# A change to a kernel

A Trainium2 kernel in raw Bass. Each change is traced through the code before it is run; then its result is given, and at the end why.

## The inputs

From the reference program:

~~~python
kernel_name = 'mk_seq_postln_d1_jaxref_r4_38a46f'
~~~

The reference program's inputs, by name, type and shape:

~~~text
L0_attn_hidden_states: float32 [2, 2048, 256]
L0_attn_Wq: float32 [256, 1024]
L0_attn_Wk: float32 [256, 128]
L0_attn_Wv: float32 [256, 128]
L0_attn_Wo: float32 [512, 256]
L0_ffn_fast_b: float32 [16, 16]
L0_ffn_w_fc: float32 [1024, 256]
L0_ffn_w_proj: float32 [256, 1024]
L0_ffn_u: float32 [1024, 16]
L0_ffn_v: float32 [16, 256]
L0_ffn_gate: float32 []
~~~

## The kernel

This version passes the check below. Parts that the changes do not touch are left out, as marked.

~~~python
from contextlib import ExitStack
import numpy as np
import concourse.bass as bass
from concourse import mybir
F32 = mybir.dt.float32
F32R = mybir.dt.float32r
ALU = mybir.AluOpType
ACT = mybir.ActivationFunctionType
AX_X = mybir.AxisListType.X
P = 128
BATCH, SEQ, HID = 2, 2048, 256
HEADS, KVH, D = 8, 2, 64
ROT = D // 4
FFN, RANK = 1024, 16
EPS = 1e-5
CHUNK = 512
NCH = SEQ // CHUNK
PAIRS = HEADS // 2
UNITS = NCH * PAIRS
STEPS = SEQ // P
HC = HID // P
KEYCH = SEQ // CHUNK
TILES = CHUNK // P
MAXES = 2 * TILES * KEYCH
# ... lines 25 to 30 stand in the diff
AHEAD = 3
PRIME = 4
def done(n):
    return n + PRIME
def attention_steps(eng, emit):
    for k in range(HEAD):
        emit(0, k)
    with eng.Fori(0, NCH - 1) as c:
        for k in range(HEAD, HEAD + PAIRS * STEPS):
            emit(c, k)
    for k in range(HEAD, PAIRS * STEPS):
        emit(NCH - 1, k)
def first(c, p):
# ... lines 44 to 50 stand in the diff
            return ctx.enter_context(nc.sbuf_tensor(name, shape, dt))
        def ps(name, shape):
            return ctx.enter_context(nc.psum_tensor(name, shape, F32))
        def sem(name):
            return ctx.enter_context(nc.semaphore(name))
        wqg_sb = sb("wqg_sb", [P, HC, 2 * HEADS * D])
        wk_sb = sb("wk_sb", [P, HC, P])
        wv_sb = sb("wv_sb", [P, HC, P])
        wo_sb = sb("wo_sb", [P, PAIRS, HID])
        wfcT = sb("wfcT", [P, HC, FFN])
        wpT = sb("wpT", [P, JT, HID], F32R)
        wp_scale = sb("wp_scale", [P, HID])
        ident = sb("ident", [P, P])
# ... lines 64 to 81 stand in the diff
        max8 = sb("max8", [P, 2 * TILES])
        mrow = sb("mrow", [2 * TILES, P], F32R)
        oge = sb("oge", [P, 3, CHUNK])
        o_sb, g_sb, e_sb = oge[:, 0, :], oge[:, 1, :], oge[:, 2, :]
        stats = sb("stats", [P, TILES, 6])
        mv = sb("mv", [P, TILES, 2])
        var_eps = sb("var_eps", [P, TILES])
# ... lines 89 to 125 stand in the diff
        q_ready = sem("q_ready")
        v_ready = sem("v_ready")
        max_ready = sem("max_ready")
# ... lines 129 to 136 left out
        ffn1_ready = sem("ffn1_ready")
        ffn2_ready = sem("ffn2_ready")
        PE_SEMS = [q_ready, v_ready, max_ready, mt_ready, scores_ready, pv_done, den_ready, gate_ready,
# ... lines 140 to 146 stand in the diff
        attn_copied = sem("attn_copied")
        x1t_copied = sem("x1t_copied")
        relu_done = sem("relu_done")
        std_done = sem("std_done")
        sq_rounded = sem("sq_rounded")
        ACT_SEMS = [q_copied, v_copied, *rounded, probs_ready, gate_copied, o_copied, attn_copied,
# ... lines 153 to 167 left out
        DVE_SEMS = [maxed, max8_done, m_copied, sum_b, den_used, recip_done, ln_chain, res_done, sq_split, y2_summed,
                    y2_done, var_ready, x1_done, post_done]
# ... lines 170 to 204 stand in the diff
            cols = slice(hd * CHUNK, (hd + 1) * CHUNK)
            total, part = acc[:, p % 2, cols], probs[:, k % RING, cols]
            if t == 1:
                eng.wait_ge(probs_ready, done(n + 1))
                eng.wait_ge(den_ready, done(b * UNITS + c * PAIRS + p - 1))
                ops.tensor_tensor(total, probs[:, (k - 1) % RING, cols], part, ALU.add).then_inc(summed, 2)
            elif t > 1:
                eng.wait_ge(probs_ready, done(n + 1))
                eng.wait_ge(summed, done(n))
                ops.tensor_tensor(total, total, part, ALU.add).then_inc(summed, 1)
        block = ctx.enter_context(nc.Block())
        @block.sync
# ... lines 217 to 257 stand in the diff
            def place_max(b, c, p):
                sp.wait_ge(m_copied, done(b * UNITS + c * PAIRS + p + 1))
                sp.dma_start(raw_words(qb[D:D + 1, p % PAIRS, :, :]), raw_words(mrow[:, :])).then_inc(m_placed, 16)
            def step(b):
# ... lines 262 to 290 stand in the diff
                    n = b * NCH + c
                    if c == 0:
                        sp.wait_ge(og_step, done(2 * UNITS * (b + 1)))
                    sp.wait_ge(res_done, done(n * TILES))
                    sp.dma_start(xres, x_tiles[:, n, :, :]).then_inc(xres_loaded, 16)
                load_residual(0)
                with sp.If(b < BATCH - 1):
                    sp.wait_ge(gate_ready, done((b + 1) * UNITS))
                    sp.dma_start(xT_sb[:, :, :], xT_v[:, :, SEQ:2 * SEQ]).then_inc(xT_loaded, 16)
                load_residual(1)
                for c in range(NCH):
                    n = b * NCH + c
                    sp.wait_ge(post_done, done(n + 1))
                    sp.dma_start(out_tiles[:, n, :, :], yout).then_inc(y_stored, 16)
                    if c + 2 < NCH:
                        load_residual(c + 2)
            sp.wait_ge(y_stored, 16 * (BATCH * NCH + 1))
        @block.tensor
# ... lines 309 to 315 stand in the diff
                mm = nc.tensor.matmul(sc[:, j // 2, (j % 2) * HID:(j % 2 + 1) * HID],
                                      uT_sb[:, j * P:(j + 1) * P], bv_sb, start=True, stop=True)
            mm.then_inc(setup_pe, 1)
            pe.wait_ge(setup_dve, 1)
            banks = [mx[:, 0, :], mx[:, 1, :], ob[:, :], misc[:, :]]
            for h in range(HC):
                for j in range(JT):
                    tr = nc.tensor.transpose(banks[2 * h + j // 4][:, (j % 4) * P:(j % 4 + 1) * P],
                                             wfc_w[:, j, h * P:(h + 1) * P], ident[:, :])
            tr.then_inc(setup_pe, 1)
            pe.wait_ge(setup_dve, 2)
            for j in range(JT):
                for h in range(HC):
                    tr = nc.tensor.transpose(sc[:, j // 2, (j % 2) * HID + h * P:(j % 2) * HID + (h + 1) * P],
                                             wp_w[:, h, j * P:(j + 1) * P], ident[:, :])
# ... lines 331 to 337 stand in the diff
            def project(w, col, chunk, semaphore):
                for h in range(HC):
                    mm = nc.tensor.matmul(misc[:, :], w[:, h, col:col + P],
                                          xT_sb[:, h, bass.ds(chunk * CHUNK, CHUNK)],
                                          start=(h == 0), stop=(h == HC - 1))
                mm.then_inc(semaphore, 1)
            def v_group(g, b):
                for i in range(TILES):
                    tile = g * TILES + i
                    for h in range(HC):
                        mm = nc.tensor.matmul(sc[:, g, i * P:(i + 1) * P], xT_sb[:, h, tile * P:(tile + 1) * P],
                                              wv_sb[:, h, :], start=(h == 0), stop=(h == HC - 1))
                mm.then_inc(v_ready, 1)
            def row_max(b, c, p, j):
# ... lines 352 to 359 stand in the diff
                                 start=True, stop=True).then_inc(max_ready, 1)
            def max_transpose(b, c, p):
                pe.wait_ge(max8_done, done(b * UNITS + c * PAIRS + p + 1))
                nc.tensor.transpose(misc[0:2 * TILES, 0:P], max8[:, :], ident[:, :]).then_inc(mt_ready, 1)
            def scores(b, c, k):
                p, t = k // STEPS, k % STEPS
                n = (b * UNITS + c * PAIRS) * STEPS + k
                keys, kv = slice(t * P, (t + 1) * P), p % PAIRS // 2
                if t == 0:
                    pe.wait_ge(m_placed, 16 * (b * UNITS + c * PAIRS + p + 2))
                pe.wait_ge(probs_ready, done(n - 1))
                for hd in range(2):
                    nc.tensor.matmul(sc[:, 2 * (k % 2) + hd, :], ka[:, kv, keys], qa[:, p % PAIRS, hd, :],
                                     start=True, stop=False)
                for hd in range(2):
                    mm = nc.tensor.matmul(sc[:, 2 * (k % 2) + hd, :], kb[0:D + 1, kv, keys],
                                          qb[0:D + 1, p % PAIRS, hd, :], start=False, stop=True)
                mm.then_inc(scores_ready, 1)
            def weighted_v(b, c, k):
# ... lines 379 to 382 left out
                if t == 0:
                    pe.wait_ge(o_copied, done(b * UNITS + c * PAIRS + p))
                for hd in range(2):
                    mm = nc.tensor.matmul(ob[hd * D:(hd + 1) * D, :], v_sb[:, t, kv * D:(kv + 1) * D],
                                          probs[:, k % RING, hd * CHUNK:(hd + 1) * CHUNK],
                                          start=(t == 0), stop=(t == STEPS - 1))
                mm.then_inc(pv_done, 1)
            def denominators(b, c, p):
# ... lines 391 to 393 left out
                for hd in range(2):
                    mm = nc.tensor.matmul(misc[hd * D:(hd + 1) * D, :], ones[:, :],
                                          acc[:, p % 2, hd * CHUNK:(hd + 1) * CHUNK], start=True, stop=True)
                mm.then_inc(den_ready, 1)
            def step(b):
                def emit(c, k):
# ... lines 400 to 422 left out
                    if t == 9:
                        if has_q(c, p):
                            pe.wait_ge(q_copied, done(b * STAGES + c * PAIRS + PRO + p + 1))
# ... lines 426 to 434 left out
            def output_projection(n, c):
                pe.wait_ge(attn_copied, done(n * HC))
                for h in range(HC):
                    for p in range(PAIRS):
                        mm = nc.tensor.matmul(sc[:, h, :], wo_sb[:, p, h * P:(h + 1) * P],
                                              og[:, c * PAIRS + p, :], start=(p == 0), stop=(p == PAIRS - 1))
                    mm.then_inc(attn_ready, 1)
            def output_transposes(n):
                pe.wait_ge(attn_copied, done((n + 1) * HC))
                pe.wait_ge(res_done, done(n * TILES))
# ... lines 445 to 450 left out
            def x1_transposes(n, x1):
                pe.wait_ge(x1_done, done((n + 1) * TILES))
# ... lines 453 to 457 left out
            def ffn_up(n):
                pe.wait_ge(x1t_copied, done((n + 1) * HC))
                for j in range(JT):
                    if j >= 2:
                        pe.wait_ge(relu_done, done(n * JT + j - 1))
                    for h in range(HC):
                        mm = nc.tensor.matmul(mx[:, j % 2, :], wfcT[:, h, j * P:(j + 1) * P], x1T[:, h, :],
                                              start=(h == 0), stop=(h == HC - 1))
                    mm.then_inc(ffn1_ready, 1)
            def ffn_down(n):
                pe.wait_ge(sq_split, done((n + 1) * JT))
                pe.wait_ge(y2_done, done(n * TILES))
                for i in range(TILES):
                    bank = (ob if i < 2 else misc)[:, (i % 2) * HID:(i % 2 + 1) * HID]
                    for j in range(JT):
                        for part in (sq_high, sq_low):
                            mm = nc.tensor.matmul(bank, part[:, j, i * P:(i + 1) * P], wpT[:, j, :],
                                                  start=(j == 0 and part is sq_high),
                                                  stop=(j == JT - 1 and part is sq_low))
                    if i % 2:
                        mm.then_inc(ffn2_ready, 1)
# ... lines 479 to 499 stand in the diff
                max_transpose(b, 0, 0)
                for j in range(4, LEAD):
                    row_max(b, 0, 1, j)
                pe.wait_ge(v_copied, done((b + 1) * TILES))
                scores(b, 0, 0)
                attention_steps(pe, step(b))
                pe.wait_ge(gate_copied, done((b + 1) * UNITS))
# ... lines 507 to 511 left out
                for c in range(NCH):
# ... lines 513 to 516 left out
                    if c + 2 < NCH:
                        if c + 2 == NCH - 1:
                            pe.wait_ge(og_step, done(2 * UNITS * (b + 1)))
# ... lines 520 to 522 left out
        def _(act):
            for s in ACT_SEMS:
                act.sem_inc(s, PRIME)
            act.wait_ge(setup_pe, 1)
            nc.scalar.copy(bv_sb, misc[0:RANK, 0:HID]).then_inc(setup_act, 1)
            act.wait_ge(setup_pe, 3)
            for h in range(HC):
                for q, bank in enumerate(([mx[:, 0, :], mx[:, 1, :]], [ob[:, :], misc[:, :]])[h]):
                    last = nc.scalar.copy(wfcT[:, h, q * CHUNK:(q + 1) * CHUNK], bank)
            last.then_inc(setup_act, 1)
            act.wait_ge(setup_pe, 4)
            for q in range(4):
# ... lines 535 to 550 stand in the diff
                               sc[:, g, :].rearrange("p (a c) -> p a c", a=TILES)).then_inc(v_copied, 1)
            def copy_o(b, c, p):
                unit = b * UNITS + c * PAIRS + p
                act.wait_ge(pv_done, done((unit + 1) * STEPS))
                act.wait_ge(og_step, done(2 * unit))
                nc.scalar.copy(o_sb, ob[:, :]).then_inc(o_copied, 1)
            def step(b):
                def emit(c, k):
                    p, t = k // STEPS, k % STEPS
                    unit = b * UNITS + c * PAIRS + p
                    n = (b * UNITS + c * PAIRS) * STEPS + k
# ... lines 562 to 565 left out
                    nc.scalar.activation(probs[:, k % RING, :].rearrange("p (h n) -> p h n", h=2),
                                         sc[:, 2 * (k % 2):2 * (k % 2) + 2, :], ACT.Exp,
                                         scale=float(D) ** -0.5).then_inc(probs_ready, 1)
# ... lines 569 to 582 stand in the diff
                for h in range(HC):
                    act.wait_ge(attn_ready, done(n * HC + h + 1))
                    nc.scalar.copy(attnT[:, h, :], sc[:, h, :]).then_inc(attn_copied, 1)
# ... lines 586 to 588 left out
            def copy_x1(n):
                act.wait_ge(ffn1_ready, done(n * JT))
                for h in range(HC):
                    act.wait_ge(x1t_ready, done(n * HC + h + 1))
                    nc.scalar.copy(x1T[:, h, :], mx[:, h, :]).then_inc(x1t_copied, 1)
            def relu(n, j):
                act.wait_ge(sq_split, done(n * JT + j + 1 - len(relu_ring)))
                act.wait_ge(ffn1_ready, done(n * JT + j + 1))
                nc.scalar.activation(relu_ring[j % 4], mx[:, j % 2, :], ACT.Relu).then_inc(relu_done, 1)
            def round_square(n, j):
                if j == 0:
                    act.wait_ge(ffn2_ready, done(2 * n))
                act.wait_ge(squared, done(n * JT + j + 1))
# ... lines 602 to 614 stand in the diff
                deviation(2 * b * NCH)
                copy_attention(b * NCH + 1)
# ... lines 617 to 632 left out
        def _(pool):
            for s in POOL_SEMS:
                pool.sem_inc(s, PRIME)
            def gated(b, c, p):
                unit = b * UNITS + c * PAIRS + p
                pool.wait_ge(recip_done, done(PARTS * (unit + 1)))
                nc.gpsimd.tensor_tensor(e_sb, e_sb, g_sb, ALU.mult).then_inc(og_step, 1)
                pool.wait_ge(og_step, done(2 * unit + 1))
                pool.wait_ge(o_copied, done(unit + 1))
                nc.gpsimd.tensor_tensor(og[:, c * PAIRS + p, :], o_sb, e_sb, ALU.mult)\
                  .then_inc(og_step, 1)
            def step(b):
                def emit(c, k):
                    p, t = k // STEPS, k % STEPS
                    add_exponentials(pool, nc.gpsimd, b, c, k, 0, sum_a)
# ... lines 648 to 666 stand in the diff
                    n = b * NCH + c
                    for j in range(JT):
                        pool.wait_ge(relu_done, done(n * JT + j + 1))
                        square = relu_ring[j % 4]
                        nc.gpsimd.tensor_tensor(square, square, square, ALU.mult).then_inc(squared, 1)
        @block.vector
        def _(dve):
# ... lines 674 to 680 stand in the diff
                chain[0] += 1
# ... lines 682 to 688 stand in the diff
            link(nc.vector.tensor_scalar(full[:, JT:JT + HC], full[:, JT:JT + HC], 1.0 / FFN, 1e-5, ALU.mult, ALU.max))
            nc.vector.tensor_scalar(half, full, 0.5, None, ALU.mult)
            link(nc.vector.tensor_scalar(neg, full, -0.5, None, ALU.mult))
            def ternary(dst, w, q):
                times = (full[:, q:q + 1], ALU.mult) if q < JT else (None, ALU.bypass)
                nc.vector.tensor_scalar(dst, w, half[:, q:q + 1], times[0], ALU.is_gt, times[1])
                return nc.vector.tensor_scalar(w, w, neg[:, q:q + 1], times[0], ALU.is_lt, times[1])
            for j in range(JT):
# ... lines 697 to 703 stand in the diff
            dve.wait_ge(setup_pe, 2)
            for j in range(JT):
                last = nc.vector.scalar_tensor_tensor(
                    out=wfc_w[:, j, :], in0=sc[:, j // 2, (j % 2) * HID:(j % 2 + 1) * HID],
                    scalar=gate_sb[:, 0:1], in1=wfc_w[:, j, :], op0=ALU.mult, op1=ALU.add)
            last.then_inc(setup_dve, 1)
            nc.vector.tensor_tensor(wp_w, wp_w, wp_nat, ALU.subtract).then_inc(setup_dve, 1)
            def reduce_max(b, c, p, j):
                unit = b * UNITS + c * PAIRS + p
# ... lines 713 to 730 left out
            def fold_denominator(b, c, p):
# ... lines 732 to 734 left out
                nc.vector.scalar_tensor_tensor(out=e_sb, in0=e_sb, scalar=1.0, in1=misc[:, :],
                                               op0=ALU.add, op1=ALU.mult).then_inc(den_used, 1)
# ... lines 737 to 763 left out
            LN_LINKS = 2 * TILES + 2
            setup_links = chain[0]
            def variances(count, src):
                base = setup_links + count * LN_LINKS
                end = TILES - 1
                nc.vector.bn_stats(stats[:, 0, :], src[:, 0, :]).then_inc(ln_chain, 1)
                for i in range(end):
                    dve.wait_ge(ln_chain, done(base + 2 * i + 1))
                    nc.vector.bn_stats(stats[:, i + 1, :], src[:, i + 1, :]).then_inc(ln_chain, 1)
                    nc.vector.bn_aggr(mv[:, i, :], stats[:, i, :]).then_inc(ln_chain, 1)
                dve.wait_ge(ln_chain, done(base + 2 * end + 1))
                nc.vector.tensor_scalar_add(var_eps[:, 0:end], mv[:, 0:end, 1], EPS).then_inc(ln_chain, 1)
                nc.vector.bn_aggr(mv[:, end, :], stats[:, end, :]).then_inc(ln_chain, 1)
                dve.wait_ge(ln_chain, done(base + 2 * TILES + 1))
                nc.vector.tensor_scalar_add(var_eps[:, end:TILES], mv[:, end:TILES, 1], EPS).then_inc(var_ready, 1)
            def normalise(count, src, dst, signal):
# ... lines 780 to 782 left out
                for i in range(TILES):
                    last = nc.vector.tensor_scalar(dst[:, i, :], src[:, i, :], mv[:, i, 0:1], rstd[:, i:i + 1],
                                                   ALU.subtract, ALU.mult)
                    if signal is not None:
                        last.then_inc(signal, 1)
                return last
            def first_norm(n, c, count):
                dve.wait_ge(xres_loaded, 16 * (n + 1))
                for i in range(TILES):
                    if i % 2 == 0:
                        dve.wait_ge(tr_ready, done(2 * n + i // 2 + 1))
                    nc.vector.tensor_tensor(y1[:, i, :], sc[:, 2 + i // 2, (i % 2) * HID:(i % 2 + 1) * HID],
                                            xres[:, i, :], ALU.add).then_inc(res_done, 1)
                dve.wait_ge(res_done, done((n + 1) * TILES))
                variances(count, y1)
                normalise(count, y1, x1s[c % 2], x1_done)
            def second_sum(n, c, count):
                for i in range(TILES):
# ... lines 801 to 803 left out
                    nc.vector.tensor_tensor(y2[:, i, :], bank, wp_scale[:, :], ALU.mult).then_inc(y2_done, 1)
                for i in range(TILES):
                    dve.wait_ge(y2_done, done(n * TILES + i + 1))
                    last = nc.vector.tensor_tensor(y2[:, i, :], y2[:, i, :], x1s[c % 2][:, i, :], ALU.add)
                last.then_inc(y2_summed, 1)
                dve.wait_ge(y2_summed, done(n + 1))
                variances(count, y2)
            def second_norm(n, count):
                dve.wait_ge(y_stored, 16 * (n + 1))
                normalise(count, y2, yout, None).then_inc(post_done, 1)
            def split_square(n, j):
                dve.wait_ge(sq_rounded, done(n * JT + j + 1))
# ... lines 816 to 825 stand in the diff
                for j in range(LEAD):
# ... lines 827 to 833 stand in the diff
                    reciprocal(b, NCH - 1, PAIRS - 1, q)
                count = 2 * NCH * b
# ... lines 836 to 847 left out
                second_norm((b + 1) * NCH - 1, count + 2 * NCH - 1)
def has_q(c, p):
# ... lines 850 to 877 stand in the diff
    aps = {k: nc.dram_tensor(f"in_{k}", v.shape, mybir.dt.from_np(v.dtype), kind="ExternalInput").ap()
           for k, v in arrays.items()}
    out = nc.dram_tensor("out_y", (BATCH * SEQ, HID), F32, kind="ExternalOutput").ap()
    layer_kernel(nc, out=out, **aps)
    r = _run(nc, [{f"in_{k}": v for k, v in arrays.items()}], core_ids=[0])
    return r.results[0]["out_y"].reshape(BATCH, SEQ, HID)
~~~

## The check

Each version is built for the chip and then run in the instruction-level simulator with its race detector on. The run must end, and the outputs must be finite and agree with the reference within bounds. A version can fail by a data race, a semaphore race, a deadlock, NaN or inf, wrong values, a read of memory that it has not written, or a refusal by the build. The simulator fills memory that was never written with NaN and refuses most reads of bytes that still belong to an earlier tile.

## Change 1, to the kernel above

~~~diff
--- before.py
+++ after.py
@@ -25,6 +25,7 @@
 JT = FFN // P
 STAGES = NCH + UNITS
 RING = 4
+SLOTS = 4
 LEAD = 12
 HEAD = 8
 PARTS = 4
@@ -44,7 +45,7 @@
     return isinstance(c, int) and c == 0 and p == 0
 def exists(c, p, ahead):
     return not (isinstance(c, int) and c == NCH - 1 and p + ahead >= PAIRS)
-def layer_kernel(nc, x, xT, wq, wk, wv, wo, fast_bT, w_fc, w_proj, uT, v_lr, gate, cos_t, sin_t, ident_in, out):
+def layer_kernel(nc, x, xT, wq, wk, wv, wo, fast_bT, w_fc, w_proj, uT, v_lr, gate, tables, ident_in, out):
     ctx = ExitStack()
     with ctx:
         def sb(name, shape, dt=F32):
@@ -64,18 +65,18 @@
         ones = sb("ones", [P, D])
         gate_sb = sb("gate_sb", [P, 1])
         xT_sb = sb("xT_sb", [P, HC, SEQ])
-        ka = sb("ka", [P, KVH, SEQ], F32R)
-        kb = sb("kb", [P, KVH, SEQ], F32R)
+        kab = sb("kab", [P, 2, KVH, SEQ], F32R)
+        ka = kab[:, 0, :, :]
+        kb = kab[:, 1, :, :]
         v_sb = sb("v_sb", [P, STEPS, P])
         qa = sb("qa", [P, PAIRS, 2, CHUNK], F32R)
         qb = sb("qb", [P, PAIRS, 2, CHUNK], F32R)
         og = sb("og", [P, UNITS, CHUNK])
-        cos_sb = sb("cos_sb", [P, 2, CHUNK])
-        sin_sb = sb("sin_sb", [P, 2, CHUNK])
-        raw = sb("raw", [P, 2, CHUNK])
-        rot = sb("rot", [P, 2, CHUNK])
-        high = sb("high", [P, 2, CHUNK], F32R)
-        low = sb("low", [P, 2, CHUNK], F32R)
+        tables_sb = sb("tables_sb", [P, 2, 2, CHUNK])
+        raw_sb = sb("raw_sb", [P, 2, CHUNK])
+        rot_sb = sb("rot_sb", [P, 2, CHUNK])
+        high_sb = sb("high_sb", [P, 2, CHUNK], F32R)
+        low_sb = sb("low_sb", [P, 2, CHUNK], F32R)
         probs = sb("probs", [P, RING, 2 * CHUNK])
         acc = sb("acc", [P, 2, 2 * CHUNK])
         maxp = sb("maxp", [P, 2, MAXES])
@@ -89,37 +90,47 @@
         std = sb("std", [P, TILES])
         rstd = sb("rstd", [P, TILES])
         scales = sb("scales", [P, 3, JT + HC])
+        probs_halves = probs[:, :, :].rearrange("p r (h n) -> p r h n", h=2)
+        acc_halves = acc[:, :, :].rearrange("p r (h n) -> p r h n", h=2)
+        table = [tables_sb[:, i, :, :] for i in range(2)] + [probs_halves[:, i, :, :] for i in range(2)]
+        raw = [raw_sb[:, i, :] for i in range(2)] + [probs_halves[:, 2, i, :] for i in range(2)]
+        rot = [rot_sb[:, i, :] for i in range(2)] + [probs_halves[:, 3, i, :] for i in range(2)]
+        high = [high_sb[:, i, :] for i in range(2)] + [acc_halves[:, i, 0, :].bitcast(F32R) for i in range(2)]
+        low = [low_sb[:, i, :] for i in range(2)] + [acc_halves[:, i, 1, :].bitcast(F32R) for i in range(2)]
         attnT = probs[:, 0, :].rearrange("p (h n) -> p h n", h=HC)
         y1 = probs[:, 1, :].rearrange("p (i c) -> p i c", c=HID)
         x1s = [probs[:, 2 + i, :].rearrange("p (i c) -> p i c", c=HID) for i in range(2)]
-        x1T = low[:, :, :].bitcast(F32)
+        x1T = low_sb[:, :, :].bitcast(F32)
         y2 = oge[:, 0:2, :].rearrange("p a (b c) -> p (a b) c", c=HID)
         xres = acc[:, 0, :].rearrange("p (i c) -> p i c", c=HID)
         yout = acc[:, 1, :].rearrange("p (i c) -> p i c", c=HID)
-        relu_ring = [raw[:, 0, :], raw[:, 1, :], high[:, 0, :].bitcast(F32), high[:, 1, :].bitcast(F32)]
+        relu_ring = [raw[0], raw[1], high[0].bitcast(F32), high[1].bitcast(F32)]
         sq_high = qa[:, :, :, :].rearrange("p a h n -> p (a h) n")
         sq_low = qb[:, :, :, :].rearrange("p a h n -> p (a h) n")
         wfc_nat = og[:, 0:4, :].rearrange("p a (b c) -> p (a b) c", c=HID)
         wfc_w = og[:, 4:8, :].rearrange("p a (b c) -> p (a b) c", c=HID)
         wp_nat = og[:, 8:12, :].rearrange("p (a b) c -> p a (b c)", a=HC)
         wp_w = og[:, 12:16, :].rearrange("p (a b) c -> p a (b c)", a=HC)
-        uT_sb = probs[0:RANK, 0, :]
-        v_lr_sb = probs[0:RANK, 1, 0:HID]
-        fbT_sb = probs[0:RANK, 2, 0:RANK]
-        bv_sb = probs[0:RANK, 3, 0:HID]
+        spare = oge[:, :, :].rearrange("p a n -> p (a n)")
+        uT_sb = spare[0:RANK, 0:FFN]
+        v_lr_sb = spare[0:RANK, FFN:FFN + HID]
+        bv_sb = spare[0:RANK, FFN + HID:FFN + 2 * HID]
+        fbT_sb = maxp[0:RANK, 0, 0:RANK]
         sc = ps("sc", [P, 4, CHUNK])
         mx = ps("mx", [P, 2, CHUNK])
         ob = ps("ob", [P, CHUNK])
         misc = ps("misc", [P, CHUNK])
+        ffn_loaded = sem("ffn_loaded")
         weights_loaded = sem("weights_loaded")
         setup_pe = sem("setup_pe")
         setup_act = sem("setup_act")
         setup_dve = sem("setup_dve")
         ones_set = sem("ones_set")
+        rot_cleared = sem("rot_cleared")
         xT_loaded = sem("xT_loaded")
-        tables_loaded = [sem(f"tables_loaded{i}") for i in range(2)]
-        rot_placed = [sem(f"rot_placed{i}") for i in range(2)]
-        placed = [sem(f"placed{i}") for i in range(2)]
+        tables_loaded = [sem(f"tables_loaded{i}") for i in range(SLOTS)]
+        rot_placed = [sem(f"rot_placed{i}") for i in range(SLOTS)]
+        placed = [sem(f"placed{i}") for i in range(SLOTS)]
         m_placed = sem("m_placed")
         xres_loaded = sem("xres_loaded")
         y_stored = sem("y_stored")
@@ -140,7 +151,7 @@
                    attn_ready, tr_ready, x1t_ready, ffn1_ready, ffn2_ready]
         q_copied = sem("q_copied")
         v_copied = sem("v_copied")
-        rounded = [sem(f"rounded{i}") for i in range(2)]
+        rounded = [sem(f"rounded{i}") for i in range(SLOTS)]
         probs_ready = sem("probs_ready")
         gate_copied = sem("gate_copied")
         o_copied = sem("o_copied")
@@ -170,35 +181,44 @@
         sum_a = sem("sum_a")
         og_step = sem("og_step")
         squared = sem("squared")
-        rope_step = [sem(f"rope_step{i}") for i in range(2)]
-        low_done = [sem(f"low_done{i}") for i in range(2)]
+        rope_step = [sem(f"rope_step{i}") for i in range(SLOTS)]
+        low_done = [sem(f"low_done{i}") for i in range(SLOTS)]
         POOL_SEMS = [sum_a, og_step, squared, *rope_step, *low_done]
         x_tiles = x.rearrange("(n i p) c -> p n i c", p=P, i=TILES)
         out_tiles = out.rearrange("(n i p) c -> p n i c", p=P, i=TILES)
         xT_v = xT.rearrange("(h p) t -> p h t", p=P)
-        def occurrence(b, s_const, c=0):
-            return b * (STAGES // 2) + c * (PAIRS // 2) + s_const // 2
-        FRONT = [("q", 0)] + [("k", n) for n in range(NCH)] + [("q", u) for u in range(1, AHEAD)]
+        FRONT = [("q", 0, 0, "dve"), ("k", 0, 1, "pool"), ("k", 1, 2, "dve"), ("k", 2, 3, "pool"),
+                 ("k", 3, 0, "dve"), ("q", 1, 1, "pool"), ("q", 2, 0, "pool")]
         PRO = len(FRONT)
-        def rope(eng, s_const, b, c=0):
-            par, i = s_const % 2, occurrence(b, s_const, c)
-            eng.wait_ge(rot_placed[par], 64 * (i + 1))
-            eng.wait_ge(tables_loaded[par], 32 * (i + 1))
-            eng.tensor_tensor(raw[:, par, :], raw[:, par, :], cos_sb[:, par, :], ALU.mult)\
-               .then_inc(rope_step[par], 1)
-            eng.tensor_tensor(rot[:, par, :], rot[:, par, :], sin_sb[:, par, :], ALU.mult)\
-               .then_inc(rope_step[par], 1)
-        def rope_add(eng, s_const, b, c=0):
-            par, i = s_const % 2, occurrence(b, s_const, c)
-            eng.wait_ge(rope_step[par], done(3 * i + 2))
-            eng.tensor_tensor(raw[:, par, :], raw[:, par, :], rot[:, par, :], ALU.add)\
-               .then_inc(rope_step[par], 1)
-        def rope_low(eng, s_const, b, c=0):
-            par, i = s_const % 2, occurrence(b, s_const, c)
-            eng.wait_ge(rounded[par], done(i + 1))
-            eng.wait_ge(placed[par], 96 * (i + 1))
-            eng.tensor_tensor(low[:, par, :], raw[:, par, :], high[:, par, :].bitcast(F32), ALU.subtract)\
-               .then_inc(low_done[par], 1)
+        per_batch = [sum(f[2] == slot for f in FRONT) + (UNITS - AHEAD + slot) // 2 * (slot < 2) for slot in range(SLOTS)]
+        def front(s):
+            return FRONT[s][2], sum(f[2] == FRONT[s][2] for f in FRONT[:s])
+        def behind(p, c):
+            slot = (p + 1) % 2
+            return slot, sum(f[2] == slot for f in FRONT) + c * (PAIRS // 2) + p // 2
+        def uses(stage, b):
+            return b * per_batch[stage[0]] + stage[1]
+        def placed_before(stage, b, more=0):
+            slot, local = stage
+            local = local + more
+            k_at = [f[0] for f in FRONT if f[2] == slot].index("k")
+            k_counted = not isinstance(local, int) or local > k_at
+            return 96 + 96 * local - 32 * k_counted + b * (96 * per_batch[slot] - 32)
+        def rope(eng, stage, b):
+            slot, i = stage[0], uses(stage, b)
+            eng.wait_ge(rot_placed[slot], 32 * (i + 1))
+            eng.wait_ge(tables_loaded[slot], 16 * (i + 1))
+            eng.tensor_tensor(raw[slot], raw[slot], table[slot][:, 0, :], ALU.mult).then_inc(rope_step[slot], 1)
+            eng.tensor_tensor(rot[slot], rot[slot], table[slot][:, 1, :], ALU.mult).then_inc(rope_step[slot], 1)
+        def rope_add(eng, stage, b):
+            slot, i = stage[0], uses(stage, b)
+            eng.wait_ge(rope_step[slot], done(3 * i + 2))
+            eng.tensor_tensor(raw[slot], raw[slot], rot[slot], ALU.add).then_inc(rope_step[slot], 1)
+        def rope_low(eng, stage, b):
+            slot, i = stage[0], uses(stage, b)
+            eng.wait_ge(rounded[slot], done(i + 1))
+            eng.wait_ge(placed[slot], placed_before(stage, b))
+            eng.tensor_tensor(low[slot], raw[slot], high[slot].bitcast(F32), ALU.subtract).then_inc(low_done[slot], 1)
         def add_exponentials(eng, ops, b, c, k, hd, summed):
             p, t = k // STEPS, k % STEPS
             n = (b * UNITS + c * PAIRS) * STEPS + k
@@ -217,41 +237,41 @@
         def _(sp):
             sp.sem_inc(m_placed, 16)
             sp.sem_inc(y_stored, 16)
-            for par in range(2):
-                sp.sem_inc(placed[par], 96)
+            for slot in range(SLOTS):
+                sp.sem_inc(placed[slot], 96)
             for dst, src in (
+                    (ident[:, :], ident_in), (gate_sb[:, :], gate), (uT_sb, uT), (v_lr_sb, v_lr), (fbT_sb, fast_bT),
                     (wfc_nat, w_fc.rearrange("(j p) c -> p j c", p=P)),
-                    (wp_nat, w_proj.rearrange("(h p) j -> p h j", p=P)),
-                    (uT_sb, uT), (v_lr_sb, v_lr), (fbT_sb, fast_bT), (gate_sb[:, :], gate), (ident[:, :], ident_in),
+                    (wp_nat, w_proj.rearrange("(h p) j -> p h j", p=P))):
+                sp.dma_start(dst, src).then_inc(ffn_loaded, 16)
+            sp.dma_start(xT_sb[:, :, :], xT_v[:, :, 0:SEQ]).then_inc(xT_loaded, 16)
+            for dst, src in (
                     (wqg_sb[:, :, :], wq.rearrange("(h p) n -> p h n", p=P)),
                     (wk_sb[:, :, :], wk.rearrange("(h p) n -> p h n", p=P)),
                     (wv_sb[:, :, :], wv.rearrange("(h p) n -> p h n", p=P)),
                     (wo_sb[:, :, :], wo.rearrange("(h p) n -> p h n", p=P))):
                 sp.dma_start(dst, src).then_inc(weights_loaded, 16)
-            sp.dma_start(xT_sb[:, :, :], xT_v[:, :, 0:SEQ]).then_inc(xT_loaded, 16)
-            def tables(s_const, b, chunk, c=0):
-                par, i = s_const % 2, occurrence(b, s_const, c)
-                sp.wait_ge(low_done[par], done(i))
-                for dst, src in ((cos_sb, cos_t), (sin_sb, sin_t)):
-                    sp.dma_start(dst[:, par, :], src[:, bass.ds(chunk * CHUNK, CHUNK)])\
-                      .then_inc(tables_loaded[par], 16)
-            def swap_rows(s_const, b, c=0):
-                par, h = s_const % 2, ROT // 2
-                sp.wait_ge(q_copied, done(b * STAGES + c * PAIRS + s_const + 1))
-                for base in (0, D):
-                    for to, frm in ((base, base + h), (base + h, base)):
-                        sp.dma_start(rot[to:to + h, par, :], raw[frm:frm + h, par, :])\
-                          .then_inc(rot_placed[par], 16)
-            def place(s_const, b, targets, c=0):
-                par, i = s_const % 2, occurrence(b, s_const, c)
-                sp.wait_ge(low_done[par], done(i + 1))
+            def load_tables(stage, b, chunk):
+                slot = stage[0]
+                sp.wait_ge(low_done[slot], done(uses(stage, b)))
+                sp.dma_start(table[slot], tables[:, bass.ds(chunk, 1), :, :].rearrange("p a b n -> p (a b) n"))\
+                  .then_inc(tables_loaded[slot], 16)
+            def swap_rows(stage, number, b):
+                slot = stage[0]
+                sp.wait_ge(q_copied, done(b * STAGES + number + 1))
+                for to, frm in ((0, 4), (4, 0)):
+                    sp.dma_start(rot[slot][to::8], raw[slot][frm::8]).then_inc(rot_placed[slot], 16)
+            def place(stage, b, targets):
+                slot = stage[0]
+                sp.wait_ge(low_done[slot], done(uses(stage, b) + 1))
                 for part, hd, dst in targets:
-                    sp.dma_start(raw_words(dst), raw_words(part[hd * D:(hd + 1) * D, par, :]))\
-                      .then_inc(placed[par], 16)
+                    src = raw_words(part[slot][hd * D:(hd + 1) * D])
+                    if len(dst.shape) == 3:
+                        src = src.unsqueeze(1).broadcast_to([D, 2, CHUNK])
+                    sp.dma_start(raw_words(dst), src).then_inc(placed[slot], 16)
             def k_targets(n):
                 keys = slice(n * CHUNK, (n + 1) * CHUNK)
-                return [t for g in range(KVH) for t in (
-                    (high, g, ka[0:D, g, keys]), (low, g, ka[D:P, g, keys]), (high, g, kb[0:D, g, keys]))]
+                return [t for g in range(KVH) for t in ((high, g, kab[0:D, :, g, keys]), (low, g, ka[D:P, g, keys]))]
             def q_targets(slot):
                 return [t for hd in range(2) for t in (
                     (high, hd, qa[0:D, slot, hd, :]), (high, hd, qa[D:P, slot, hd, :]), (low, hd, qb[0:D, slot, hd, :]))]
@@ -262,29 +282,44 @@
                 def emit(c, k):
                     p, t = k // STEPS, k % STEPS
                     unit = b * UNITS + c * PAIRS + p
-                    s_const = NCH + AHEAD + p
                     if t == 2 and has_q(c, p):
-                        tables(s_const, b, c + (p + AHEAD) // PAIRS, c)
+                        load_tables(behind(p, c), b, c + (p + AHEAD) // PAIRS)
                     if t == 6 and has_q(c, p):
-                        swap_rows(s_const, b, c)
+                        swap_rows(behind(p, c), PRO + c * PAIRS + p, b)
                     if t == 14 and has_q(c, p):
-                        place(s_const, b, q_targets((p + AHEAD) % PAIRS), c)
+                        place(behind(p, c), b, q_targets((p + AHEAD) % PAIRS))
                     if t == 13 and exists(c, p, 1):
                         place_max(b, c, p + 1)
                 return emit
             with sp.Fori(0, BATCH) as b:
                 sp.wait_ge(ones_set, 3)
                 sp.wait_ge(post_done, done(b * NCH))
-                chunk_of = [n if what == "k" else 0 for what, n in FRONT]
-                tables(0, b, 0)
-                tables(1, b, 0)
-                swap_rows(0, b)
-                for s, (what, n) in enumerate(FRONT):
-                    if s + 1 < PRO:
-                        swap_rows(s + 1, b)
-                    place(s, b, k_targets(n) if what == "k" else q_targets(n))
-                    if s + 2 < PRO:
-                        tables(s + 2, b, chunk_of[s + 2])
+                def front_tables(s):
+                    load_tables(front(s), b, FRONT[s][1] if FRONT[s][0] == "k" else 0)
+                def front_swap(s):
+                    if FRONT[s][2] >= 2:
+                        sp.wait_ge(rot_cleared, b + 1)
+                    swap_rows(front(s), s, b)
+                def front_place(s):
+                    what, n = FRONT[s][0:2]
+                    place(front(s), b, k_targets(n) if what == "k" else q_targets(n))
+                for s in range(SLOTS):
+                    front_tables(s)
+                for s in range(SLOTS):
+                    front_swap(s)
+                front_place(0)
+                front_tables(4)
+                front_swap(4)
+                front_place(1)
+                front_tables(5)
+                front_place(2)
+                front_swap(5)
+                front_place(3)
+                front_place(4)
+                front_tables(6)
+                front_swap(6)
+                front_place(5)
+                front_place(6)
                 place_max(b, 0, 0)
                 attention_steps(sp, step(b))
                 def load_residual(c):
@@ -309,7 +344,7 @@
         def _(pe):
             for s in PE_SEMS:
                 pe.sem_inc(s, PRIME)
-            pe.wait_ge(weights_loaded, 16 * 11)
+            pe.wait_ge(ffn_loaded, 16 * 7)
             nc.tensor.matmul(misc[0:RANK, 0:HID], fbT_sb, v_lr_sb, start=True, stop=True).then_inc(setup_pe, 1)
             pe.wait_ge(setup_act, 1)
             for j in range(JT):
@@ -331,7 +366,7 @@
             pe.wait_ge(setup_act, 2)
             pe.wait_ge(ones_set, 3)
             for i in range(2):
-                mm = nc.tensor.matmul(misc[i * D:(i + 1) * D, 0:HID], ones[:, :], acc[:, 0, 0:HID],
+                mm = nc.tensor.matmul(misc[i * D:(i + 1) * D, 0:HID], ones[:, :], wp_scale[:, :],
                                       start=True, stop=True)
             mm.then_inc(setup_pe, 1)
             pe.wait_ge(setup_act, 3)
@@ -352,8 +387,8 @@
                 kc, hd, st = j // (2 * TILES), j // TILES % 2, j % TILES
                 unit = b * UNITS + c * PAIRS + p
                 if j == 0 and not first(c, p):
-                    s = NCH + p
-                    pe.wait_ge(placed[s % 2], 96 * (occurrence(b, s, c) + 2))
+                    stage = behind(p - AHEAD, c)
+                    pe.wait_ge(placed[stage[0]], placed_before(stage, b, 1))
                 pe.wait_ge(maxed, done(unit * MAXES + j - 1))
                 nc.tensor.matmul(mx[:, j % 2, :], qa[:, p % PAIRS, hd, st * P:(st + 1) * P],
                                  ka[:, p % PAIRS // 2, kc * CHUNK:(kc + 1) * CHUNK],
@@ -479,21 +514,30 @@
             with pe.Fori(0, BATCH) as b:
                 pe.wait_ge(xT_loaded, 16 * (b + 1))
                 pe.wait_ge(post_done, done(b * NCH))
-                for s, (what, n) in enumerate(FRONT):
+                pe.wait_ge(weights_loaded, 16 * 4)
+                def front_project(s):
+                    what, n = FRONT[s][0:2]
                     pe.wait_ge(q_copied, done(b * STAGES + s))
                     if what == "k":
                         project(wk_sb, 0, n, q_ready)
                     else:
                         project(wqg_sb, n * P, 0, q_ready)
-                    if s in (1, 2, 3, 4):
-                        v_group(s - 1, b)
-                for n in range(KEYCH):
-                    s = FRONT.index(("k", n))
+                def front_maxima(n):
+                    s = [f[0:2] for f in FRONT].index(("k", n))
                     if n == 0:
-                        pe.wait_ge(placed[0], 96 * (occurrence(b, 0) + 2))
-                    pe.wait_ge(placed[s % 2], 96 * (occurrence(b, s) + 2))
+                        pe.wait_ge(placed[0], placed_before(front(0), b, 1))
+                    pe.wait_ge(placed[FRONT[s][2]], placed_before(front(s), b, 1))
                     for j in range(2 * TILES * n, 2 * TILES * (n + 1)):
                         row_max(b, 0, 0, j)
+                front_project(0)
+                for s in range(1, PRO - 2):
+                    front_project(s)
+                    v_group(s - 1, b)
+                front_project(PRO - 2)
+                front_maxima(0)
+                front_project(PRO - 1)
+                for n in range(1, KEYCH):
+                    front_maxima(n)
                 for j in range(4):
                     row_max(b, 0, 1, j)
                 pe.wait_ge(q_copied, done(b * STAGES + PRO))
@@ -535,16 +579,18 @@
                 nc.scalar.copy(wpT[:, 2 * q:2 * q + 2, :], sc[:, q, :].rearrange("p (a c) -> p a c", a=2))
             last = nc.scalar.copy(wp_scale[:, :], misc[:, 0:HID])
             last.then_inc(setup_act, 1)
-            def copy_stage(s_const, b, c=0):
-                par, i = s_const % 2, occurrence(b, s_const, c)
-                act.wait_ge(q_ready, done(b * STAGES + c * PAIRS + s_const + 1))
-                act.wait_ge(low_done[par], done(i))
-                nc.scalar.copy(raw[:, par, :], misc[:, :]).then_inc(q_copied, 1)
-            def round_stage(s_const, b, c=0):
-                par, i = s_const % 2, occurrence(b, s_const, c)
-                act.wait_ge(rope_step[par], done(3 * i + 3))
-                act.wait_ge(placed[par], 96 * (i + 1))
-                nc.scalar.copy(high[:, par, :], raw[:, par, :]).then_inc(rounded[par], 1)
+            def copy_stage(stage, number, b):
+                slot = stage[0]
+                act.wait_ge(q_ready, done(b * STAGES + number + 1))
+                act.wait_ge(low_done[slot], done(uses(stage, b)))
+                nc.scalar.copy(raw[slot], misc[:, :]).then_inc(q_copied, 1)
+            def round_stage(stage, b):
+                slot = stage[0]
+                if slot >= 2:
+                    act.wait_ge(y_stored, 16 * (NCH * b + 1))
+                act.wait_ge(rope_step[slot], done(3 * uses(stage, b) + 3))
+                act.wait_ge(placed[slot], placed_before(stage, b))
+                nc.scalar.copy(high[slot], raw[slot]).then_inc(rounded[slot], 1)
             def copy_v(g, b):
                 act.wait_ge(v_ready, done(b * TILES + g + 1))
                 nc.scalar.copy(v_sb[:, g * TILES:(g + 1) * TILES, :],
@@ -569,14 +615,14 @@
                     if t == 0 and not first(c, p):
                         copy_o(b, c, p - 1)
                     if t == 6 and has_q(c, p):
-                        copy_stage(PRO + p, b, c)
+                        copy_stage(behind(p, c), PRO + c * PAIRS + p, b)
                     if t == 10:
                         act.wait_ge(gate_ready, done(unit + 1))
                         act.wait_ge(og_step, done(2 * unit))
                         nc.scalar.activation(e_sb, misc[:, :], ACT.Exp, scale=-1.0)
                         nc.scalar.copy(g_sb, misc[:, :]).then_inc(gate_copied, 1)
                     if t == 11 and has_q(c, p):
-                        round_stage(PRO + p, b, c)
+                        round_stage(behind(p, c), b)
                 return emit
             def copy_attention(n):
                 act.wait_ge(tr_ready, done(2 * n))
@@ -602,13 +648,21 @@
                 nc.scalar.copy(sq_high[:, j, :], relu_ring[j % 4]).then_inc(sq_rounded, 1)
             with act.Fori(0, BATCH) as b:
                 act.wait_ge(post_done, done(b * NCH))
-                copy_stage(0, b)
-                for s in range(PRO):
-                    if s + 1 < PRO:
-                        copy_stage(s + 1, b)
-                    if 1 <= s + 1 <= TILES:
-                        copy_v(s, b)
-                    round_stage(s, b)
+                copy_stage(front(0), 0, b)
+                copy_stage(front(1), 1, b)
+                copy_v(0, b)
+                for s in range(2, PRO):
+                    if s == 4:
+                        copy_v(TILES - 1 - 1, b)
+                    copy_stage(front(s), s, b)
+                    if s == 2 or s == 4:
+                        copy_v({2: 1, 4: 3}[s], b)
+                    if s < 5:
+                        round_stage(front(s - 2), b)
+                    else:
+                        round_stage(front(s - 2), b)
+                round_stage(front(PRO - 2), b)
+                round_stage(front(PRO - 1), b)
                 attention_steps(act, step(b))
                 copy_o(b, NCH - 1, PAIRS - 1)
                 copy_attention(b * NCH)
@@ -648,19 +702,21 @@
                     if t == 7 and not first(c, p):
                         gated(b, c, p - 1)
                     if t == 8 and has_q(c, p):
-                        rope(nc.gpsimd, PRO + p, b, c)
+                        rope(nc.gpsimd, behind(p, c), b)
                     if t == 9 and has_q(c, p):
-                        rope_add(nc.gpsimd, PRO + p, b, c)
+                        rope_add(nc.gpsimd, behind(p, c), b)
                     if t == 12 and has_q(c, p):
-                        rope_low(nc.gpsimd, PRO + p, b, c)
+                        rope_low(nc.gpsimd, behind(p, c), b)
                 return emit
             with pool.Fori(0, BATCH) as b:
                 pool.wait_ge(post_done, done(b * NCH))
-                for s in range(2, PRO):
-                    rope(nc.gpsimd, s, b)
-                    rope_add(nc.gpsimd, s, b)
-                    rope_low(nc.gpsimd, s, b)
+                nc.gpsimd.memset(probs[:, 3, :], 0.0).then_inc(rot_cleared, 1)
                 pool.wait_ge(y_stored, 16 * (NCH * b + 1))
+                for s in range(PRO):
+                    if FRONT[s][3] == "pool":
+                        rope(nc.gpsimd, front(s), b)
+                        rope_add(nc.gpsimd, front(s), b)
+                        rope_low(nc.gpsimd, front(s), b)
                 attention_steps(pool, step(b))
                 gated(b, NCH - 1, PAIRS - 1)
                 with pool.Fori(0, NCH) as c:
@@ -674,7 +730,7 @@
             for s in DVE_SEMS:
                 dve.sem_inc(s, PRIME)
             nc.vector.memset(kb[D:D + 1, :, :].bitcast(F32), 1.0).then_inc(ones_set, 1)
-            nc.vector.memset(rot[:, :, :], 0.0).then_inc(ones_set, 1)
+            nc.vector.memset(rot_sb[:, :, :], 0.0).then_inc(ones_set, 1)
             nc.vector.memset(ones[:, :], 1.0).then_inc(ones_set, 1)
             chain = [0]
             def link(ins):
@@ -682,7 +738,7 @@
                 ins.then_inc(ln_chain, 1)
                 dve.wait_ge(ln_chain, done(chain[0]))
             full, half, neg = scales[:, 0, :], scales[:, 1, :], scales[:, 2, :]
-            dve.wait_ge(weights_loaded, 16 * 11)
+            dve.wait_ge(ffn_loaded, 16 * 7)
             nc.vector.tensor_reduce(full[:, 0:JT], wfc_nat, AX_X, ALU.add, apply_absolute_value=True)
             link(nc.vector.tensor_reduce(full[:, JT:JT + HC], wp_nat, AX_X, ALU.add, apply_absolute_value=True))
             nc.vector.tensor_scalar(full[:, 0:JT], full[:, 0:JT], 1.0 / HID, 1e-5, ALU.mult, ALU.max)
@@ -697,7 +753,7 @@
                 last = ternary(wfc_w[:, j, :], wfc_nat[:, j, :], j)
             for h in range(HC):
                 last = ternary(wp_w[:, h, :], wp_nat[:, h, :], JT + h)
-                last = nc.vector.tensor_scalar(acc[:, 0, h * P:(h + 1) * P], ident[:, :],
+                last = nc.vector.tensor_scalar(wp_scale[:, h * P:(h + 1) * P], ident[:, :],
                                                full[:, JT + h:JT + h + 1], None, ALU.mult)
             link(last)
             link(nc.vector.tensor_tensor(wfc_w, wfc_w, wfc_nat, ALU.subtract))
@@ -816,10 +872,13 @@
                 nc.vector.tensor_tensor(sq_low[:, j, :], relu_ring[j % 4], sq_high[:, j, :].bitcast(F32),
                                         ALU.subtract).then_inc(sq_split, 1)
             with dve.Fori(0, BATCH) as b:
-                for s in range(2):
-                    rope(nc.vector, s, b)
-                    rope_add(nc.vector, s, b)
-                    rope_low(nc.vector, s, b)
+                for s in range(PRO):
+                    if FRONT[s][3] == "dve":
+                        rope(nc.vector, front(s), b)
+                        rope_add(nc.vector, front(s), b)
+                        if FRONT[s][2] >= 2:
+                            dve.wait_ge(y_stored, 16 * (NCH * b + 1))
+                        rope_low(nc.vector, front(s), b)
                 for j in range(MAXES):
                     reduce_max(b, 0, 0, j)
                 final_max(b, 0, 0)
@@ -827,7 +886,6 @@
                     reduce_max(b, 0, 1, j)
                     if j == 3:
                         copy_max(b, 0, 0)
-                dve.wait_ge(y_stored, 16 * (NCH * b + 1))
                 attention_steps(dve, step(b))
                 fold_denominator(b, NCH - 1, PAIRS - 1)
                 for q in range(PARTS):
@@ -850,28 +908,34 @@
     return not (isinstance(c, int) and c == NCH - 1 and p >= 1)
 def raw_words(ap):
     return ap.bitcast(F32)
+def head_order():
+    half, rest = ROT // 2, list(range(ROT, D))
+    order = []
+    for i in range(half):
+        order += [i] + rest[6 * i:6 * i + 3] + [half + i] + rest[6 * i + 3:6 * i + 6]
+    return np.array(order)
 def rotary_tables():
     inv = (np.float32(1) / np.power(10000.0, np.arange(0, ROT, 2) / ROT).astype(np.float32)).astype(np.float32)
     angle = (np.arange(SEQ, dtype=np.float32)[None, :] * inv[:, None]).astype(np.float64)
     cos, sin = np.ones((P, SEQ), np.float32), np.zeros((P, SEQ), np.float32)
-    h = ROT // 2
     for base in (0, D):
-        cos[base:base + h] = cos[base + h:base + 2 * h] = np.cos(angle)
-        sin[base:base + h] = -np.sin(angle)
-        sin[base + h:base + 2 * h] = np.sin(angle)
-    return cos, sin
+        first_half, second_half = slice(base, base + D, 8), slice(base + 4, base + D, 8)
+        cos[first_half] = cos[second_half] = np.cos(angle)
+        sin[first_half], sin[second_half] = -np.sin(angle), np.sin(angle)
+    return np.stack([t.reshape(P, NCH, CHUNK) for t in (cos, sin)], axis=2)
 def kernel(**inputs):
     import concourse.bacc as _bacc
     from concourse.bass_utils import run_bass_kernel_spmd as _run
     a = {k: np.asarray(v) for k, v in inputs.items()}
     x = a["L0_attn_hidden_states"].reshape(BATCH * SEQ, HID)
-    cos, sin = rotary_tables()
+    order = head_order()
+    columns = np.concatenate([h * D + order for h in range(HEADS)] + [np.arange(HEADS * D, 2 * HEADS * D)])
     arrays = {
-        "x": x, "xT": x.T, "wq": a["L0_attn_Wq"], "wk": a["L0_attn_Wk"], "wv": a["L0_attn_Wv"],
+        "x": x, "xT": x.T, "wq": a["L0_attn_Wq"][:, columns], "wk": a["L0_attn_Wk"][:, columns[:KVH * D]], "wv": a["L0_attn_Wv"],
         "wo": a["L0_attn_Wo"], "fast_bT": a["L0_ffn_fast_b"].T, "w_fc": a["L0_ffn_w_fc"],
         "w_proj": a["L0_ffn_w_proj"], "uT": a["L0_ffn_u"].T, "v_lr": a["L0_ffn_v"],
         "gate": np.broadcast_to(a["L0_ffn_gate"].reshape(1, 1), (P, 1)),
-        "cos_t": cos, "sin_t": sin, "ident_in": np.eye(P, dtype=np.float32),
+        "tables": rotary_tables(), "ident_in": np.eye(P, dtype=np.float32),
     }
     arrays = {k: np.ascontiguousarray(v) for k, v in arrays.items()}
     nc = _bacc.Bacc("TRN2", target_bir_lowering=False, num_devices=1)
~~~

### Trace

1. The diff in order.
   - SLOTS = 4. One `tables` input replaces cos and sin. `ka`/`kb` become views of `kab`.
   - `table`, `raw`, `rot`, `high`, `low` become lists of four. Slots 2 and 3 lie in `probs` and `acc`.
   - Setup operands move to `oge` and `maxp`.
   - New semaphores are `ffn_loaded` and `rot_cleared`. Per-slot semaphores grow to four.
   - FRONT gains slot and engine. `uses`, `placed_before` and `behind` replace `occurrence`.
   - SP gets new load order, merged row swaps, a broadcast K placement and a hand-written front order.
   - PE waits on `ffn_loaded` at 16*7 and `weights_loaded` at 16*4, reads `wp_scale` for the diagonal, and projects in a new order.
   - ACT gets new `copy_stage`, `round_stage` and front loop.
   - Pool gets a memset and its share of the front. DVE writes the diagonal into `wp_scale` and moves its `y_stored` wait.
   - The host permutes columns and packs tables.

2. Host layout. `head_order` emits 8 entries for each of 8 values of i, with i at row 8i and 8+i at row 8i+4. The tables use `slice(base, base + D, 8)` and `slice(base + 4, base + D, 8)`. The swap moves `raw[slot][4::8]` to `rot[slot][0::8]` and back, 16 partitions each way. Queries and keys are permuted alike, so scores keep their value. `np.stack(..., axis=2)` gives [P, NCH, 2, CHUNK], which matches `tables[:, bass.ds(chunk, 1), :, :]`. The step of 8 partitions is in the leading dimension; the Trainium skill's DMA rules warn about later dimensions stepping partitions, and this is not one.

3. Setup moves. `oge` holds 1536 words: 1024 + 256 + 256 fit exactly. `ffn_loaded` has seven DMAs and `weights_loaded` four, which equal the waits. Is `wp_scale` read by PE before ACT overwrites it? DVE writes it before `setup_dve`, on which PE waits; ACT copies into it after `setup_pe` 4, which is incremented by the matmul that reads it. The reuse is ordered.

4. Placement counts. A Q stage places 6*16 = 96, a K stage 4*16 = 64, priming is 96.
   - Slot 0 holds stages 0, 4, 6 (q0, k3, q2). After q0, `placed_before(front(0), 0, 1)` = 192. After k3 it is 96 + 192 - 32 = 256, which is 96 + 96 + 64.
   - Slot 2 after k1: 96 + 96 - 32 = 160.
   - `per_batch` is 9, 9, 1, 1, and 6 + 7 = 13 later Q stages match `has_q`.
   - `row_max` for c = 0, p = 1: `behind(-2, 0)` gives slot 1, local 1, wait 256 = 96 + 64 + 96.
   - A middle trip, c = 1, p = 0: `behind(-3, 1)` gives slot 0, local 3, the stage of `behind(1, 0)`.
   - The counts agree.

5. Overlays on `probs` and `acc`. Can the first Exp overwrite `table[2]` (`probs[:, 0]`) while DVE's rope reads it? Exp waits for scores, which PE issues after `front_maxima(1)` waits for `placed[2]`, and placement follows `low_done[2]`. Slot 3 is held likewise by `front_maxima(2)`. For batch 1, `high[3]` in the `yout` half of `acc` is guarded by `act.wait_ge(y_stored, 16 * (NCH * b + 1))`, and Pool has the same wait before its writes. DVE still meets its moved wait at stage 2, before attention. `rot[2]` and `rot[3]` are cleared by Pool and SP waits for `rot_cleared`. These close.

6. Front order on ACT, run for b = 0. Before the loop: copy 0, copy 1, `copy_v(0)`.
   - s = 2: copy 2, `copy_v(1)`, round 0.
   - s = 3: copy 3, round 1.
   - s = 4: `copy_v(2)`, copy 4, `copy_v(3)`, round 2.
   - s = 5: copy 5, round 3.
   - s = 6: copy 6, then round 4.
   - After the loop: round 5, round 6.

   Both arms of `if s < 5` call the same `round_stage(front(s - 2), b)`, so no stage rounds earlier.

7. Is each copy's slot free when ACT reaches it? `copy_stage` waits `act.wait_ge(low_done[slot], done(uses(stage, b)))`, and `low_done` starts at 4.
   - Copy 4: slot 0, uses 1, wait 5. It needs `rope_low` of stage 0, whose rounding was issued at s = 2. PE's project 4 needs only q_copied 8, given by copy 3. It proceeds.
   - Copy 5: slot 1, uses 1, wait 5. It needs `rope_low` of stage 1, rounded at s = 3. It proceeds. PE's project 5 waits q_copied 9, given by copy 4.
   - Copy 6: `FRONT[6] = ("q", 2, 0, "pool")`, slot 0. Earlier slot-0 entries are stages 0 and 4, so uses = 2 and the wait is `low_done[0] >= 6`.

8. Who brings `low_done[0]` to 6? Stage 0 brings it to 5. The next increment is DVE's `rope_low` for stage 4, `("k", 3, 0, "dve")`. It first executes `eng.wait_ge(rounded[slot], done(i + 1))` with i = 1, which is `rounded[0] >= 6`. `rounded[0]` is primed to 4 and round 0 makes it 5. Only `round_stage(front(4))` makes it 6, and ACT issues that after copy 6 in the same trip. Could Pool supply the increment instead? Its slot-0 stage is 6, whose `rope` needs `rot_placed[0] >= 96`, hence SP's swap 6, hence q_copied from copy 6 itself. SP also stands at `front_place(4)`, waiting for `low_done[0] >= 6`.

9. Can ACT pass a blocked copy? The Trainium skill says the ScalarE queue is strict FIFO, so round 4 cannot run ahead of copy 6. The cycle is copy 6 → `low_done[0]` 6 → DVE low 4 → `rounded[0]` 6 → round 4 → copy 6. PE also stops later, in `front_maxima(3)`, for `placed[0]`.

10. Forecast. Nothing in the setup or earlier stages shows a value error or an unordered access. The cycle in steps 7 to 9 uses constant counts in the first batch and holds on every schedule. A refusal over the broadcast DMA source is only possible. The run is expected to stop in the front of batch 0 with ACT, DVE and SP waiting on slot 0.

Verdict before the run: it deadlocks (chance of passing: 3 in 100).

### Result

The version deadlocked.

~~~text
DeadlockException: Deadlock detected!
simulate(): machine quiescent with 7 timeline(s) still parked — deadlock:
  Core 0: PE waits for DVE, DVE waits for ACT, ACT waits for PE.
  The program has branches, so an instruction said to be still to come may never run.
  Core 0: PE is stuck at I-602 (Matmult, kernel.py:393): maxed (Sem150) is 4 and must be >= 5. DVE I-6821 (TensorReduce, kernel.py:773) would add 1, but comes 4 instructions after I-6808, where DVE is stuck; 255 more instructions would add to it.
  Core 0: DVE is stuck at I-6808 (RegisterAlu, just before kernel.py:221): rounded0 (Sem138) is 5 and must be >= 6. ACT I-3902 (TensorCopy, kernel.py:593) adds 1 on each pass of its loop, and ACT is stuck in that loop at I-3955; 4 more instructions would add to it.
  Core 0: ACT is stuck at I-3955 (RegisterAlu, just before kernel.py:586): q_ready (Sem123) is 10 and must be >= 11. PE I-521 (Matmult, kernel.py:375) adds 1 on each pass of its loop, and PE is stuck in that loop at I-602; 11 more instructions would add to it.
  Core 0: SP is stuck at I-164 (DMACopy, kernel.py:271): low_done0 (Sem171) is 5 and must be >= 6. PL I-5692 (TensorTensor, kernel.py:221) would add 1, but comes 10 instructions after I-5667, where PL is stuck; 4 more instructions would add to it.
  Core 0: PL is stuck at I-5667 (RegisterAlu, just before kernel.py:221): rounded1 (Sem139) is 5 and must be >= 6. ACT I-3910 (TensorCopy, kernel.py:593) adds 1 on each pass of its loop, and ACT is stuck in that loop at I-3955; 4 more instructions would add to it.
~~~

## Trying a fix

Steps 8 and 9 found it: ACT issues copy 6 before round 4. ACT's `q_ready` 10 of 11 is that copy, DVE's `rounded0` 5 of 6 that round. PE's `maxed` 4 of 5, in `front_maxima(0)`, adds another path. Round 4 must precede copy 6.

~~~diff
--- before.py
+++ after.py
@@ -655,10 +655,10 @@
                     if s == 4:
                         copy_v(TILES - 1 - 1, b)
+                    if s >= 5:
+                        round_stage(front(s - 2), b)
                     copy_stage(front(s), s, b)
                     if s == 2 or s == 4:
                         copy_v({2: 1, 4: 3}[s], b)
                     if s < 5:
-                        round_stage(front(s - 2), b)
-                    else:
                         round_stage(front(s - 2), b)
                 round_stage(front(PRO - 2), b)
~~~

Round 4 needs only stage 4's rope and `placed[0]` at 192, neither of which needs copy 6. DVE then reaches `reduce_max`, PE leaves `front_maxima(0)` and projects stage 6. Round 3 now precedes copy 5, and its inputs need nothing from copy 5. Each stage is still rounded once. What remains is a race in the `probs` and `acc` overlays, hidden until now, most likely in batch 1; the recounted guards order those accesses. Chance of passing: 87 in 100.

The patched version passed the check.

The run confirms that both paths through copy 6 are gone and that the counts and overlays behind the stop hold in both batches; the patched version was not run on a chip. The patch cures the fault. Its condition `s >= 5` also puts round 3 ahead of copy 5, which the deadlock did not require. That half was not tested alone.

## Why change 1 failed

The rule is that a stage's round must be issued before any copy whose waits rest on that round, directly or through another engine's queue. It comes from the code's queue order and its unmeetable waits.

Before the change, round s followed copy s+1, so it stood ahead of copy s+2, the next one in its slot. PE also issued every front projection before its first `row_max`. The Trainium skill's statement that ScalarE is strict FIFO means that a chip would hang too (not run).

The trace in hindsight. The verdict was right. Steps 6 to 8 decided it by finding round 4 behind copy 6. The cycle in step 9 through `low_done[0]` is in the code, but ACT stops one wait earlier, at `q_ready`, so the reported cycle runs through PE.

Step 9 is false in "PE also stops later, in `front_maxima(3)`": PE stops in `front_maxima(0)` at j = 2. Step 10 is false in "ACT, DVE and SP waiting on slot 0" as regards ACT, which waits on `q_ready`. SP's stop matches step 8. The build doubt over the broadcast source in step 10 is settled, since the program was built and simulated, and the patched version passed with that source unchanged.

To carry over. When copy and round stages are reordered on a FIFO engine, take each wait of the blocked stage in program order. Check that its increment does not depend, directly or through another engine's queue, on a stage issued behind it.
